# A change to a kernel

A Trainium2 kernel in Tile for eight cores. Each change is traced through the code before it is run; then its result is given, and at the end why.

## The inputs

From the reference program:

~~~python
kernel_name = 'mk_conv_seq_d1_conv_nhwc512_0f6552'
_drawn_inputs = setup_float32
def setup_float32(seed: int = 0):
    np.random.seed(seed)
    _w = jnp.asarray
    def _rec_inputs():
        import jax
        import jax.numpy as jnp
        _gk = jax.random.key(0)
        x = -0.0001748 + 1 * jax.random.normal(jax.random.fold_in(_gk, 1), (16, 30, 30, 512), jnp.float32)
        return x
    x = _rec_inputs()
    def _L0_conv_setup():
        import jax, jax.numpy as jnp
        import numpy as np
        D_MODEL = 512
        NUM_HEADS = 8
        BIAS_SIZE = 2 * 30 - 1
        LN_EPS = 1e-05
        def _spatial_bias_matrix(spatial_bias, H, W):
            idx = jnp.arange(H * W)
            hh, ww = (idx // W, idx % W)
            dist = jnp.abs(hh[:, None] - hh[None, :]) + jnp.abs(ww[:, None] - ww[None, :])
            return spatial_bias[:, 0][dist]
        key = jax.random.key(0)
        ks = jax.random.split(key, 12)
        d = D_MODEL
        s = 1.0 / np.sqrt(d)
        inp = {'x': jax.random.normal(ks[0], (16, 30, 30, d), dtype=jnp.float32), 'wq': jax.random.normal(ks[1], (d, d), dtype=jnp.float32) * s, 'bq': jnp.zeros((d,), jnp.float32), 'wk': jax.random.normal(ks[2], (d, d), dtype=jnp.float32) * s, 'bk': jnp.zeros((d,), jnp.float32), 'wv': jax.random.normal(ks[3], (d, d), dtype=jnp.float32) * s, 'bv': jnp.zeros((d,), jnp.float32), 'wo': jax.random.normal(ks[4], (d, d), dtype=jnp.float32) * s, 'bo': jnp.zeros((d,), jnp.float32), 'ln_gamma': jnp.ones((d,), jnp.float32), 'ln_beta': jnp.zeros((d,), jnp.float32), 'spatial_bias': jax.random.normal(ks[5], (BIAS_SIZE, BIAS_SIZE), dtype=jnp.float32) * 0.02}
        return inp
    _L0_conv_all = _L0_conv_setup()
    _L0_conv_in = {k: v for k, v in _L0_conv_all.items() if k in ('wq', 'bq', 'wk', 'bk', 'wv', 'bv', 'wo', 'bo', 'ln_gamma', 'ln_beta', 'spatial_bias', )}
    del _L0_conv_all
    return {
        "x": x,
        "L0_conv_wq": _L0_conv_in["wq"],
        "L0_conv_bq": _L0_conv_in["bq"],
        "L0_conv_wk": _L0_conv_in["wk"],
        "L0_conv_bk": _L0_conv_in["bk"],
        "L0_conv_wv": _L0_conv_in["wv"],
        "L0_conv_bv": _L0_conv_in["bv"],
        "L0_conv_wo": _L0_conv_in["wo"],
        "L0_conv_bo": _L0_conv_in["bo"],
        "L0_conv_ln_gamma": _L0_conv_in["ln_gamma"],
        "L0_conv_ln_beta": _L0_conv_in["ln_beta"],
        "L0_conv_spatial_bias": _L0_conv_in["spatial_bias"],
    }
def setup_float32(seed=0):
    import zlib
    import numpy as np
    out = dict(_drawn_inputs(seed))
    spreads = {'L0_conv_bq': (0.0, 0.8),
     'L0_conv_bk': (0.0, 2.0),
     'L0_conv_bv': (0.0, 0.1),
     'L0_conv_bo': (0.0, 0.1),
     'L0_conv_ln_gamma': (1.0, 0.2),
     'L0_conv_ln_beta': (0.0, 0.1)}
    factors = {'L0_conv_spatial_bias': 39.002}
    for name, (base, spread) in spreads.items():
        noise = np.random.default_rng([zlib.crc32(name.encode()), seed]).standard_normal(out[name].shape)
        drawn = base * np.exp(spread * noise) if base else spread * noise
        out[name] = jnp.asarray(drawn.astype(out[name].dtype))
    for name, factor in factors.items():
        out[name] = (out[name] * factor).astype(out[name].dtype)
    return out
def setup_inputs():
    return {k: jnp.asarray(v).astype(jnp.bfloat16) for k, v in setup_float32(0).items()}
~~~

## The kernel

This version passes the check below.

~~~python
import numpy as np
import concourse.bass as bass
import concourse.masks as masks
from concourse import mybir
from concourse.libnrt import ArmIdentity, get_dma_mask_from_physical
ACT = mybir.ActivationFunctionType
OP = mybir.AluOpType
BF = mybir.dt.bfloat16
F32 = mybir.dt.float32
EPS = 1e-5
NTOK, D, NKT, G = 900, 512, 7, 30
CN = 450
QT = [(0, 128), (128, 128), (256, 128), (384, 66)]
CH = [[(0, 450, QT), (450, 450, QT)],
      [(q, 128, [(0, 128)]) for q in range(0, 768, 128)] + [(q, 66, [(0, 66)]) for q in (768, 834)]]
XT = [[(q0 + t, m) for q0, _, tiles in CH[b] for t, m in tiles] for b in range(2)]
PIECES = [(0, 0, 0, 4), (0, 1, 0, 4)] + [(1, c, 0, 1) for c in range(8)]
def kt_groups(n):
    g = 512 // n
    return [list(range(k, min(k + g, NKT))) for k in range(0, NKT, g)]
def piece_rows(b, c, t0, t1):
    q0, _, tiles = CH[b][c]
    n = sum(m for _, m in tiles[t0:t1])
    return b * NTOK + q0 + tiles[t0][0], n
def input_shard_spec():
    return {"x": (("core_a", "core_b", "hbm"), None, None, None)}
def _rank_table():
    arms = [ArmIdentity(k, n=128) for k in range(128)]
    return {a.logical: a for a in arms}
def kernel(tc, ins, outs):
    nc = tc.nc
    x = ins["x"][:].rearrange("b h w d -> (b h w) d")
    out = outs[0][:].rearrange("b h w d -> (b h w) d")
    W = {n: ins[f"L0_conv_w{n}"] for n in "qkvo"}
    B = {n: ins[f"L0_conv_b{n}"] for n in "qkvo"}
    sbias = ins["L0_conv_spatial_bias"]
    by_rank = _rank_table()
    PE, DVE, ACTE, POOL, SP = nc.tensor, nc.vector, nc.scalar, nc.gpsimd, nc.sync
    import contextlib
    with contextlib.ExitStack() as es:
        cst = es.enter_context(tc.tile_pool(name="cst", bufs=1))
        ppool = es.enter_context(tc.tile_pool(name="pp", bufs=24))
        wk2 = es.enter_context(tc.tile_pool(name="wk2", bufs=2))
        wk3 = es.enter_context(tc.tile_pool(name="wk3", bufs=3))
        ps_sc = es.enter_context(tc.tile_pool(name="ps_sc", bufs=2, space=bass.MemoryType.PSUM))
        ps_m = es.enter_context(tc.tile_pool(name="ps_m", bufs=4, space=bass.MemoryType.PSUM))
        dr = es.enter_context(tc.tile_pool(name="dr", bufs=1, space=bass.MemoryType.DRAM))
        land = [dr.tile([8, piece_rows(*p)[1], D], BF, name=f"land{i}", addr_space="Local")
                for i, p in enumerate(PIECES)]
        HT = dr.tile([G, 59 * G], BF, name="HT", addr_space="Local")
        xn = [cst.tile([128, 8, D], BF, name=f"xn{b}") for b in range(2)]
        wt = {n: cst.tile([128, 4, D], BF, name=f"w{n}") for n in "qkvo"}
        z = cst.tile([G, G], BF, name="z")
        ACTE.dma_start(out=z[:], in_=bass.AP(sbias, 0, [[59, G], [59, G]]))
        def load_x(b, eng):
            for i, n in ((0, 3), (3, 1), (4, 3), (7, 1)) if b == 0 else ((0, 6), (6, 1), (7, 1)):
                r0 = b * NTOK + XT[b][i][0]
                m = XT[b][i][1]
                eng.dma_start(out=xn[b][:m, i:i + n, :], in_=x[r0:r0 + n * m, :].rearrange("(t p) d -> p t d", p=m))
        load_x(0, SP)
        def load_w(n, eng, c0=0, c1=D):
            eng.dma_start(out=wt[n][:, :, c0:c1], in_=W[n][:, c0:c1].rearrange("(t p) o -> p t o", p=128))
        load_w("k", ACTE, 0, 128)
        load_w("q", ACTE, 0, 128)
        load_w("k", ACTE, 128)
        load_w("q", ACTE, 128)
        warm = cst.tile([128, 512], BF, name="warm")
        DVE.memset(warm[:], 0.0)
        dummy = cst.tile([128, 1], F32, name="dummy")
        ACTE.activation(dummy[:], warm[:, 0:1], ACT.Exp)
        ident = cst.tile([128, 128], BF, name="ident")
        masks.make_identity(nc, ident[:])
        perm = cst.tile([G, 59], BF, name="perm")
        POOL.memset(perm[:], 0.0)
        for sgn in (1, -1):
            POOL.affine_select(out=perm[:], in_=perm[:], compare_op=OP.not_equal, fill=1.0,
                               base=-29 * sgn, pattern=[[sgn, 59]], channel_multiplier=-1)
        bc = {}
        def bcast(name, src, eng):
            t = cst.tile([128, D], BF, name=name)
            eng.dma_start(out=t[:], in_=bass.AP(src, 0, [[0, 128], [1, D]]))
            bc[name] = t
        mask = cst.tile([32, 8], F32, name="mask")
        POOL.memset(mask[:], 1.0)
        POOL.affine_select(out=mask[:], in_=mask[:], compare_op=OP.is_ge, fill=0.0,
                           base=0, pattern=[[-4, 8]], channel_multiplier=1)
        POOL.affine_select(out=mask[:], in_=mask[:], compare_op=OP.is_ge, fill=0.0,
                           base=3, pattern=[[4, 8]], channel_multiplier=-1)
        neghalf = cst.tile([128, 1], F32, name="neghalf")
        POOL.memset(neghalf[:], -0.5)
        bqk = {}
        for n in "kq":
            raw = cst.tile([128, 4], BF, name=f"b{n}r")
            POOL.dma_start(out=raw[:], in_=B[n][:].rearrange("(t p) -> p t", p=128))
            bqk[n] = raw
        bcast("bv", B["v"], POOL)
        for n in "kq":
            raw = bqk[n]
            bqk[n] = cst.tile([128, 4], F32, name=f"b{n}f")
            POOL.tensor_copy(bqk[n][:], raw[:])
        E = cst.tile([128, NKT, NTOK], BF, name="E")
        EL = cst.tile([32, NTOK], BF, name="EL")
        hta = HT[:]
        def bias_table():
            zp = ps_m.tile([59, G], F32, name="m")
            PE.matmul(zp[:], perm[:], z[:], start=True, stop=True)
            r = cst.tile([59, 59], BF, name="rtab")
            ACTE.activation(r[:, 29:59], zp[:], ACT.Exp)
            DVE.tensor_copy(bass.AP(r[:].tensor, r[:].offset + 28, [list(r[:].ap[0]), [-1, 29]]), r[:, 30:59])
            hm = cst.tile([59, G, G], BF, name="hm")
            DVE.tensor_copy(hm[:], bass.AP(r[:].tensor, r[:].offset + 29, [list(r[:].ap[0]), [-1, G], [1, G]]))
            load_w("v", SP)
            SP.dma_start(out=bass.AP(hta.tensor, hta.offset, [[G, 59], [59 * G, G], [1, G]]), in_=hm[:])
            for t in (0, 4, 1, 5, 2, 6, 3):
                eng = SP if t < 4 else POOL
                k, end = t * 128, t * 128 + 128
                while k < end:
                    kh, kw = divmod(k, G)
                    n = min(G - kw, end - k)
                    eng.dma_start(
                        out=E[k - t * 128:k - t * 128 + n, t, :],
                        in_=bass.AP(hta.tensor, hta.offset + kw * 59 * G + (29 - kh) * G, [[59 * G, n], [1, NTOK]]))
                    k += n
            for h in range(8):
                SP.dma_start(out=EL[4 * h:4 * h + 4, :],
                             in_=bass.AP(hta.tensor, hta.offset + 26 * 59 * G, [[59 * G, 4], [1, NTOK]]))
            load_x(1, SP)
            bcast("bo", B["o"], SP)
            load_w("o", SP)
            bcast("ga", ins["L0_conv_ln_gamma"], SP)
            bcast("be", ins["L0_conv_ln_beta"], SP)
        xT = [cst.tile([128, 4, NTOK], BF, name=f"xT{b}") for b in range(2)]
        QTt = [[cst.tile([128, NTOK], BF, name=f"Q{b}{j}") for j in range(4)] for b in range(2)]
        KTt = [[cst.tile([128, NTOK], BF, name=f"K{b}{j}") for j in range(4)] for b in range(2)]
        V = [cst.tile([128, NKT, 8, 66], BF, name=f"V{b}") for b in range(2)]
        VL = [cst.tile([128, 8, 66], BF, name=f"VL{b}") for b in range(2)]
        KL = [cst.tile([128, 4, 128], BF, name=f"KL{b}") for b in range(2)]
        PL = [cst.tile([128, NTOK], BF, name=f"PL{b}") for b in range(2)]
        R = cst.tile([128, 40, 8], F32, name="R")
        for b in range(2):
            POOL.memset(KL[b][:], 0.0)
            POOL.memset(VL[b][:], 0.0)
            POOL.memset(V[b][:, :, :, 64:65], 1.0)
            POOL.memset(PL[b][:], 0.0)
        POOL.memset(R[:], 1.0)
        clock, waiting = [0], []
        def later(steps, fn, *a):
            waiting.append((clock[0] + steps, len(waiting), fn, a))
        def step():
            clock[0] += 1
            for w in sorted([w for w in waiting if w[0] <= clock[0]], key=lambda w: w[:2]):
                waiting.remove(w)
                w[2](*w[3])
        def t_x(b, i):
            q0, p = XT[b][i]
            ps = ps_m.tile([128, 4, 128], BF, name="m")
            for d in range(4):
                PE.transpose(ps[:, d, :p], xn[b][:p, i, 128 * d:128 * d + 128], ident[:p, :p])
            o = xT[b][:, :, q0:q0 + p]
            if b == 0 and i % 2:
                later(1, ACTE.copy, o, ps[:, :, :p])
            else:
                later(1, DVE.tensor_copy, o, ps[:, :, :p])
        def add_bo(b, i):
            p = XT[b][i][1]
            POOL.tensor_tensor(xn[b][:p, i, :], xn[b][:p, i, :], bc["bo"][:p, :], OP.add)
        def proj(b, n, j, h):
            dst = (QTt if n == "q" else KTt)[b][j]
            ps = ps_m.tile([128, 512], F32, name="m")
            for d in range(4):
                PE.matmul(ps[:, :CN], wt[n][:, d, 128 * j:128 * j + 128], xT[b][:, d, h * CN:h * CN + CN],
                          start=d == 0, stop=d == 3)
            o = dst[:, h * CN:h * CN + CN]
            if n == "q" or b + j > 0:
                later(1, lambda: ACTE.activation(o, ps[:, :CN], ACT.Identity, bias=bqk[n][:, j:j + 1]))
            else:
                later(1, lambda: DVE.tensor_scalar(o, ps[:, :CN], bqk[n][:, j:j + 1], None, OP.add))
            if n == "k" and h == 1:
                for e in range(2):
                    later(3, POOL.tensor_copy, KL[b][64 * e:64 * e + 64, j, 8 * j + 4 * e:8 * j + 4 * e + 4],
                          dst[64 * e:64 * e + 64, 896:900])
        bvv = bc["bv"][:].rearrange("p (h d) -> p h d", h=8)
        def vproj(b, t):
            ps = ps_m.tile([128, 512], F32, name="m")
            for d in range(4):
                PE.matmul(ps[:], xT[b][:, d, 128 * t:128 * t + 128], wt["v"][:, d, :], start=d == 0, stop=d == 3)
            later(1, DVE.tensor_tensor, V[b][:, t, :, 0:64], ps[:].rearrange("p (h d) -> p h d", h=8), bvv, OP.add)
        xl = {}
        def xrep(b):
            xl[b] = cst.tile([128, 4, 32, 4], BF, name="xl")
            POOL.tensor_copy(xl[b][:], xT[b][:, :, 896:900].unsqueeze(2).to_broadcast([128, 4, 32, 4]))
        def vleft(b):
            ps = ps_m.tile([128, 512], F32, name="m")
            for d in range(4):
                PE.matmul(ps[:], xl[b][:, d, :, :].rearrange("p a b -> p (a b)"), wt["v"][:, d, :], start=d == 0, stop=d == 3)
            tmp = cst.tile([32, 8, 64], F32, name="vltmp")
            def evac():
                DVE.tensor_tensor(tmp[:], ps[0:32, :].rearrange("p (h d) -> p h d", h=8), bvv[0:32], OP.add)
                DVE.tensor_tensor(VL[b][0:32, :, 0:64], tmp[:], mask[:].unsqueeze(2).to_broadcast([32, 8, 64]), OP.mult)
                DVE.tensor_copy(VL[b][0:32, :, 64:65], mask[:].unsqueeze(2))
            later(1, evac)
        def sleft(b, c):
            ps = ps_m.tile([128, 512], F32, name="m")
            for j in range(4):
                PE.matmul(ps[:, :CN], KL[b][:, j, :], QTt[b][j][:, c * CN:c * CN + CN], start=j == 0, stop=j == 3)
            p = PL[b][:, c * CN:c * CN + CN]
            later(1, lambda: ACTE.activation(p[0:32, :], ps[0:32, :CN], ACT.Exp, scale=0.125))
            later(3, DVE.tensor_tensor, p[0:32, :], p[0:32, :], EL[:, c * CN:c * CN + CN], OP.mult)
        P = {}
        def score(u, ks):
            b, c, j = u
            q0, n, _ = CH[b][c]
            nk = len(ks)
            ps = ps_sc.tile([128, 2, 512], F32, name="sc")
            p = ppool.tile([128, 2, 512], BF, name="P")
            for i, k in enumerate(ks):
                P[u, k] = (p, i * n)
                for h in range(2):
                    PE.matmul(ps[:, h, i * n:i * n + n], KTt[b][j][64 * h:64 * h + 64, 128 * k:128 * k + 128],
                              QTt[b][j][64 * h:64 * h + 64, q0:q0 + n], start=True, stop=True)
            ACTE.activation(p[:, :, :nk * n], ps[:, :, :nk * n], ACT.Exp, scale=0.125)
            on_pool = c < 6 and ks[0] == 4 if nk > 1 else ks[0] in (2, 5)
            eng = POOL if on_pool else DVE
            if nk == 1:
                return (eng.tensor_tensor, p[:, :, :n], p[:, :, :n],
                        E[:, ks[0], q0:q0 + n].unsqueeze(1).to_broadcast([128, 2, n]), OP.mult)
            pv = p[:, :, :nk * n].rearrange("p h (k q) -> p h k q", k=nk)
            return (eng.tensor_tensor, pv, pv,
                    E[:, ks[0]:ks[0] + nk, q0:q0 + n].unsqueeze(1).to_broadcast([128, 2, nk, n]), OP.mult)
        ctx = {}
        ctxT = {}
        def av(u, half):
            b, c, j = u
            cq0, n, tiles = CH[b][c]
            if half == 0:
                ctx[u] = wk3.tile([128, 4, 128], BF, name="ctx")
            pst = ps_m.tile([128, 512], F32, name="m")
            ps = pst[:, 0:260].rearrange("p (a h d) -> p a h d", a=2, h=2)
            mine = tiles[2 * half:2 * half + 2]
            for qi, (q0, m) in enumerate(mine):
                PE.matmul(ps[:m, qi, :, :], PL[b][:, cq0 + q0:cq0 + q0 + m], VL[b][:, 2 * j:2 * j + 2, 0:65],
                          start=qi == 0, stop=False, skip_group_check=True)
            for qi, (q0, m) in enumerate(mine):
                for h in range(2):
                    for kt in range(NKT):
                        p, o = P[u, kt]
                        PE.matmul(ps[:m, qi, h, :], p[:, h, o + q0:o + q0 + m], V[b][:, kt, 2 * j + h, 0:65],
                                  start=False, stop=kt == NKT - 1, skip_group_check=True)
            rr = R[:, units.index(u), 4 * half:4 * half + 4].rearrange("p (a h) -> p a h", a=2)
            if len(mine) == 2 and mine[1][1] == 128:
                groups = [(0, 2, 128)]
            else:
                groups = [(a, a + 1, m) for a, (_, m) in enumerate(mine)]
            def evac():
                for a0, a1, m in groups:
                    DVE.reciprocal(rr[:m, a0:a1, :], ps[:m, a0:a1, :, 64])
                    DVE.tensor_tensor(
                        ctx[u][:m, 2 * half + a0:2 * half + a1, :].rearrange("p a (h d) -> p a h d", h=2),
                        ps[:m, a0:a1, :, 0:64],
                        rr[:m, a0:a1, :].unsqueeze(3).to_broadcast([m, a1 - a0, 2, 64]), OP.mult)
            later(1, evac)
        def ctr(u):
            b, c, j = u
            _, n, tiles = CH[b][c]
            if (b, c) not in ctxT:
                ctxT[b, c] = wk2.tile([128, 4, CN if len(tiles) > 1 else 128], BF, name="ctxT" if len(tiles) > 1 else "ctxTs")
            ps = ps_m.tile([128, 512], BF, name="m")
            for qt, (q0, m) in enumerate(tiles):
                PE.transpose(ps[:, q0:q0 + m], ctx[u][:m, qt, :], ident[:m, :m])
            later(1, DVE.tensor_copy, ctxT[b, c][:, j, :n], ps[:, :n])
        O = {}
        def oproj(b, c, qt):
            cq0, _, tiles = CH[b][c]
            q0, m = tiles[qt]
            i = [t for t, _ in XT[b]].index(cq0 + q0)
            if qt == 0:
                O[b, c] = (cst.tile([128, 4, D], BF, name=f"o{b}{c}") if len(tiles) > 1
                           else wk3.tile([128, 1, D], BF, name="o1"))
            ps = ps_m.tile([128, 512], F32, name="m")
            for j in range(4):
                PE.matmul(ps[:m, :], ctxT[b, c][:, j, q0:q0 + m], wt["o"][:, j, :], start=j == 0, stop=j == 3)
            st = wk3.tile([128, 6], F32, name="st")
            mv = wk3.tile([128, 2], F32, name="mv")
            rs = wk3.tile([128, 2], F32, name="rs")
            rt = wk3.tile([128, D], F32, name="rt")
            yt = wk3.tile([128, D], BF, name="yt")
            later(1, DVE.tensor_tensor, rt[:m, :], ps[:m, :], xn[b][:m, i, :], OP.add)
            def stats():
                DVE.bn_stats(st[:m, :], rt[:m, :])
                DVE.bn_aggr(mv[:m, :], st[:m, :])
                POOL.tensor_scalar(rs[:m, 0:1], mv[:m, 1:2], EPS, None, OP.add)
                POOL.tensor_tensor(rs[:m, 0:1], rs[:m, 0:1], neghalf[:m, :], OP.pow)
                POOL.tensor_scalar(rs[:m, 1:2], mv[:m, 0:1], rs[:m, 0:1], -1.0, OP.mult, OP.mult)
            def norm():
                ACTE.activation(yt[:m, :], rt[:m, :], ACT.Identity, bias=rs[:m, 1:2], scale=rs[:m, 0:1])
            def scale():
                DVE.tensor_tensor(yt[:m, :], yt[:m, :], bc["ga"][:m, :], OP.mult)
                DVE.tensor_tensor(O[b, c][:m, qt, :], yt[:m, :], bc["be"][:m, :], OP.add)
            later(2, stats)
            later(5, norm)
            later(7, scale)
        outk = out.rearrange("(k r) d -> k r d", k=8)
        def send(cc, i):
            b, c, t0, t1 = PIECES[i]
            o = O[b, c]
            r0, n = piece_rows(*PIECES[i])
            parts, at = [], 0
            nf = sum(1 for _, m in CH[b][c][2][t0:t1] if m == 128)
            if nf:
                parts.append((0, nf * 128, o[:, t0:t0 + nf, :]))
            if nf < t1 - t0:
                parts.append((nf * 128, 66, o[:66, t1 - 1, :]))
            def rows(ap, n):
                return ap.rearrange("(t p) d -> p t d", p=128) if n >= 128 else ap
            for arm in tc.SwitchCoreId([mybir.EngineType.Pool, mybir.EngineType.SP], n=128):
                rank = arm.logical % 8
                base = arm.logical - rank
                if rank == 0:
                    if i == 0:
                        cc.wait_entry_barrier(synchronizes=[l[:] for l in land])
                    for p0, pn, src in parts:
                        SP.dma_start(out=rows(out[r0 + p0:r0 + p0 + pn, :], pn), in_=src)
                    cnt = sum(len(parts) *
                              get_dma_mask_from_physical(by_rank[base + k].pa.phys, arm.pa.phys).bit_count()
                              for k in range(1, 8))
                    cc.wait_inc(cc.sems[i], cnt, acquire=[land[i][:]])
                    SP.dma_start(out=outk[1:8, r0:r0 + n, :], in_=land[i][1:8, :, :])
                else:
                    dst = by_rank[base].pa
                    kw = dict(remote_sem=cc.sems[i], pid=dst.pnc, routing_id=dst.rid,
                              dma_engine_mask=get_dma_mask_from_physical(arm.pa.phys, dst.phys))
                    for p0, pn, src in parts:
                        cc.remote_dma(rows(land[i][rank, p0:p0 + pn, :], pn), src, **kw)
        units = [(b, c, j) for b in range(2) for c in range(len(CH[b])) for j in range(4)]
        kts = [(u, k) for u in units for k in kt_groups(CH[u[0]][u[1]][1])]
        bursts = [kts[i:i + 2] for i in range(0, len(kts), 2)]
        unit_start, unit_end = {}, {}
        for i, bu in enumerate(bursts):
            for u, k in bu:
                unit_start.setdefault(u, i)
                unit_end[u] = i
        with tc.collective(replica_groups=[list(range(8))], shared_outs=[l[:] for l in land], sems=len(PIECES)) as cc:
            with tc.manual_schedule(engines={mybir.EngineType.PE, mybir.EngineType.DVE, mybir.EngineType.Activation,
                                                  mybir.EngineType.Pool, mybir.EngineType.SP}):
                wp = ps_m.tile([128, 512], F32, name="m")
                for i in range(8):
                    PE.matmul(wp[:], warm[:, 0:128], warm[:], start=True, stop=True)
                for i in range(4):
                    t_x(0, i)
                    step()
                step()
                bias_table()
                for i in range(4, 8):
                    t_x(0, i)
                    step()
                for n, h in (("k", 0), ("q", 0), ("k", 1), ("q", 1)):
                    proj(0, n, 0, h)
                    step()
                xrep(0)
                F = []
                def add(name, dl, cost, pre, fn, *a):
                    F.append((dl, len(F), name, cost, pre, fn, a))
                for j in range(1, 4):
                    for n in "kq":
                        for h in range(2):
                            add((n, 0, j, h), unit_start[(0, 0, j)] - 2, 0.95, [], proj, 0, n, j, h)
                for b in range(2):
                    first = 2 if b == 0 else unit_start[(1, 0, 0)] - 2
                    for t in range(NKT):
                        add(("v", b, t), first + t * (1 if b == 0 else 0.7), 1.08, [(("x", b, 7), 2)], vproj, b, t)
                    if b:
                        add(("xl", b), first - 3, 0.0, [(("x", b, 7), 2)], xrep, b)
                    add(("vl", b), first + (6.5 if b == 0 else 4), 1.08, [(("xl", b), 2)], vleft, b)
                for i in range(8):
                    add(("x", 1, i), unit_start[(0, 1, 1)] + i / 4, 0.27, [(("u", (0, 0, 1)), 2)], t_x, 1, i)
                for j in range(4):
                    for n in "kq":
                        for h in range(2):
                            add((n, 1, j, h), unit_start[(1, 0, j)] - 4 + j, 0.95, [(("x", 1, 7), 2)], proj, 1, n, j, h)
                for b in range(2):
                    for c in range(2):
                        for i in range(4):
                            add(("bo", b, 4 * c + i), unit_start[(0, 0, 3) if b == 0 else (0, 1, 2)] + 2 * (4 * c + i), 0.0,
                                [(("x", b, 7), 2), (("u", (0, 0, 2)), 2)], add_bo, b, 4 * c + i)
                        pre = [((n, b, j, 1), 2) for n in "kq" for j in range(4)]
                        add(("sl", b, c), (unit_end[(0, c, 0)] + (4 if c == 0 else -2)) if b == 0 else unit_start[(1, 0, 3)] + c, 0.95, pre, sleft, b, c)
                nb = len(bursts)
                OPDL = {(0, 0): unit_end[(0, 0, 3)] + 9, (0, 1): unit_end[(0, 1, 3)] + 8}
                for ui, u in enumerate(units):
                    b, c, j = u
                    tiles = CH[b][c][2]
                    big = len(tiles) > 1
                    dl = unit_end[u] + (7 if big else 5 if c < 2 else 3)
                    q0, n, _ = CH[b][c]
                    pre = [(("u", u), 2)] + [(("sl", b, h), 3) for h in range(2) if q0 < h * CN + CN and q0 + n > h * CN] + [
                        (("v", b, NKT - 1), 2), (("vl", b), 2)]
                    nh = (len(tiles) + 1) // 2
                    for h in range(nh):
                        add(("av", u, h), dl + 0.1 * h, 1.1 if big else 0.55, pre, av, u, h)
                    add(("ct", u), dl + (1.2 if big else 0.8), 0.27 if big else 0.1,
                        [(("av", u, nh - 1), 1)], ctr, u)
                    if j == 3:
                        for qt in range(len(tiles)):
                            odl = OPDL[b, c] + 2 * qt if big else dl + 1
                            add(("op", b, c, qt), odl, 1.08, [(("ct", (b, c, jj)), 1) for jj in range(4)],
                                oproj, b, c, qt)
                        for i, (pb, pc, t0, t1) in enumerate(PIECES):
                            if (pb, pc) == (b, c):
                                add(("send", i), (OPDL[b, c] + 2 * t1 - 1.5) if big else dl + 1.1, 0.0,
                                    [(("op", b, c, t1 - 1), 0)], later, 8, send, cc, i)
                F.sort()
                early = sum(f[3] for f in F if f[0] < 32)
                emitted = {("x", 0, 7): -9, ("xl", 0): -9, ("k", 0, 0, 1): -9, ("q", 0, 0, 1): -9}
                complete = set(emitted)
                done = 0.0
                def ready(f, i):
                    return all(p in complete and (i is None or emitted[p] + lag <= i) for p, lag in f[4])
                def run(f, i):
                    F.remove(f)
                    before = list(waiting)
                    f[5](*f[6])
                    emitted[f[2]] = i
                    new = [w[0] - clock[0] for w in waiting if w not in before]
                    if new:
                        later(max(new), complete.add, f[2])
                    else:
                        complete.add(f[2])
                    if f[3]:
                        step()
                        if mults and mults[0][0] <= i:
                            multiply()
                    return f[3]
                mults = []
                def multiply():
                    _, u, end, m = mults.pop(0)
                    m[0](*m[1:])
                    if end:
                        complete.add(("u", u))
                for i, bu in enumerate(bursts):
                    done0 = done
                    for u, k in bu:
                        mults.append((i + (3 if i < 2 else 2 if i < 5 else 1), u, NKT - 1 in k, score(u, k)))
                        if NKT - 1 in k:
                            emitted["u", u] = i
                    step()
                    while F:
                        due = next((f for f in F if f[0] <= i and ready(f, None)), None)
                        cand = next((f for f in F if ready(f, i)), None)
                        if due is not None:
                            done += run(due, i)
                        elif cand is not None and (done < early * (i + 1) / 32 if i < 30 else done < done0 + 2.2):
                            done += run(cand, i)
                        else:
                            break
                    while mults and mults[0][0] <= i:
                        multiply()
                    print("BURST", i, round(done - done0, 2))
                while mults:
                    multiply()
                while F:
                    f = next((f for f in F if ready(f, None)), None)
                    if f is None:
                        step()
                    else:
                        run(f, nb + 9)
                while waiting:
                    step()
~~~

## The check

Each version is built for the chip and then run in the instruction-level simulator with its race detector on. The run must end, and the outputs must be finite and agree with the reference within bounds. A version can fail by a data race, a semaphore race, a deadlock, NaN or inf, wrong values, a read of memory that it has not written, or a refusal by the build. The simulator fills memory that was never written with NaN and refuses most reads of bytes that still belong to an earlier tile. Tile gives a tile its slot at its first write; tiles of one tag take their slots in the order in which the code first writes them, while other ready work may be reordered; a deadlock over slots is found when the kernel is built.

## Change 1, to the kernel above

~~~diff
--- before.py
+++ after.py
@@ -42,6 +42,7 @@
         ppool = es.enter_context(tc.tile_pool(name="pp", bufs=24))
         wk2 = es.enter_context(tc.tile_pool(name="wk2", bufs=2))
         wk3 = es.enter_context(tc.tile_pool(name="wk3", bufs=3))
+        wk8 = es.enter_context(tc.tile_pool(name="wk8", bufs=8))
         ps_sc = es.enter_context(tc.tile_pool(name="ps_sc", bufs=2, space=bass.MemoryType.PSUM))
         ps_m = es.enter_context(tc.tile_pool(name="ps_m", bufs=4, space=bass.MemoryType.PSUM))
         dr = es.enter_context(tc.tile_pool(name="dr", bufs=1, space=bass.MemoryType.DRAM))
@@ -233,7 +234,7 @@
             b, c, j = u
             cq0, n, tiles = CH[b][c]
             if half == 0:
-                ctx[u] = wk3.tile([128, 4, 128], BF, name="ctx")
+                ctx[u] = wk3.tile([128, 4, 128], BF, name="ctx") if len(tiles) > 1 else wk8.tile([128, 1, 128], BF, name="ctxs")
             pst = ps_m.tile([128, 512], F32, name="m")
             ps = pst[:, 0:260].rearrange("p (a h d) -> p a h d", a=2, h=2)
             mine = tiles[2 * half:2 * half + 2]
@@ -263,19 +264,16 @@
             b, c, j = u
             _, n, tiles = CH[b][c]
             if (b, c) not in ctxT:
-                ctxT[b, c] = wk2.tile([128, 4, CN if len(tiles) > 1 else 128], BF, name="ctxT" if len(tiles) > 1 else "ctxTs")
+                ctxT[b, c] = (wk2.tile([128, 4, CN], BF, name="ctxT") if len(tiles) > 1
+                                 else wk3.tile([128, 4, 128], BF, name="ctxTs"))
             ps = ps_m.tile([128, 512], BF, name="m")
             for qt, (q0, m) in enumerate(tiles):
                 PE.transpose(ps[:, q0:q0 + m], ctx[u][:m, qt, :], ident[:m, :m])
             later(1, DVE.tensor_copy, ctxT[b, c][:, j, :n], ps[:, :n])
-        O = {}
         def oproj(b, c, qt):
             cq0, _, tiles = CH[b][c]
             q0, m = tiles[qt]
             i = [t for t, _ in XT[b]].index(cq0 + q0)
-            if qt == 0:
-                O[b, c] = (cst.tile([128, 4, D], BF, name=f"o{b}{c}") if len(tiles) > 1
-                           else wk3.tile([128, 1, D], BF, name="o1"))
             ps = ps_m.tile([128, 512], F32, name="m")
             for j in range(4):
                 PE.matmul(ps[:m, :], ctxT[b, c][:, j, q0:q0 + m], wt["o"][:, j, :], start=j == 0, stop=j == 3)
@@ -288,6 +286,7 @@
             def stats():
                 DVE.bn_stats(st[:m, :], rt[:m, :])
                 DVE.bn_aggr(mv[:m, :], st[:m, :])
+            def rstd():
                 POOL.tensor_scalar(rs[:m, 0:1], mv[:m, 1:2], EPS, None, OP.add)
                 POOL.tensor_tensor(rs[:m, 0:1], rs[:m, 0:1], neghalf[:m, :], OP.pow)
                 POOL.tensor_scalar(rs[:m, 1:2], mv[:m, 0:1], rs[:m, 0:1], -1.0, OP.mult, OP.mult)
@@ -295,14 +294,15 @@
                 ACTE.activation(yt[:m, :], rt[:m, :], ACT.Identity, bias=rs[:m, 1:2], scale=rs[:m, 0:1])
             def scale():
                 DVE.tensor_tensor(yt[:m, :], yt[:m, :], bc["ga"][:m, :], OP.mult)
-                DVE.tensor_tensor(O[b, c][:m, qt, :], yt[:m, :], bc["be"][:m, :], OP.add)
+                DVE.tensor_tensor(xn[b][:m, i, :], yt[:m, :], bc["be"][:m, :], OP.add)
             later(2, stats)
-            later(5, norm)
-            later(7, scale)
+            later(4, rstd)
+            later(7, norm)
+            later(9, scale)
         outk = out.rearrange("(k r) d -> k r d", k=8)
         def send(cc, i):
             b, c, t0, t1 = PIECES[i]
-            o = O[b, c]
+            o = xn[b][:, [t for t, _ in XT[b]].index(CH[b][c][0] + CH[b][c][2][0][0]):, :]
             r0, n = piece_rows(*PIECES[i])
             parts, at = [], 0
             nf = sum(1 for _, m in CH[b][c][2][t0:t1] if m == 128)
@@ -390,24 +390,24 @@
                     b, c, j = u
                     tiles = CH[b][c][2]
                     big = len(tiles) > 1
-                    dl = unit_end[u] + (7 if big else 5 if c < 2 else 3)
+                    dl = unit_end[u] + (7 if big else 6)
                     q0, n, _ = CH[b][c]
-                    pre = [(("u", u), 2)] + [(("sl", b, h), 3) for h in range(2) if q0 < h * CN + CN and q0 + n > h * CN] + [
+                    pre = [(("u", u), 2 if big else 4)] + [(("sl", b, h), 3) for h in range(2) if q0 < h * CN + CN and q0 + n > h * CN] + [
                         (("v", b, NKT - 1), 2), (("vl", b), 2)]
                     nh = (len(tiles) + 1) // 2
                     for h in range(nh):
                         add(("av", u, h), dl + 0.1 * h, 1.1 if big else 0.55, pre, av, u, h)
-                    add(("ct", u), dl + (1.2 if big else 0.8), 0.27 if big else 0.1,
-                        [(("av", u, nh - 1), 1)], ctr, u)
+                    add(("ct", u), dl + (1.2 if big else 3), 0.27 if big else 0.1,
+                        [(("av", u, nh - 1), 1 if big else 2)], ctr, u)
                     if j == 3:
                         for qt in range(len(tiles)):
-                            odl = OPDL[b, c] + 2 * qt if big else dl + 1
-                            add(("op", b, c, qt), odl, 1.08, [(("ct", (b, c, jj)), 1) for jj in range(4)],
+                            odl = OPDL[b, c] + 2 * qt if big else dl + 5
+                            add(("op", b, c, qt), odl, 1.08, [(("ct", (b, c, jj)), 1 if big else 2) for jj in range(4)],
                                 oproj, b, c, qt)
                         for i, (pb, pc, t0, t1) in enumerate(PIECES):
                             if (pb, pc) == (b, c):
-                                add(("send", i), (OPDL[b, c] + 2 * t1 - 1.5) if big else dl + 1.1, 0.0,
-                                    [(("op", b, c, t1 - 1), 0)], later, 8, send, cc, i)
+                                add(("send", i), (OPDL[b, c] + 2 * t1 - 1.5) if big else dl + 5.1, 0.0,
+                                    [(("op", b, c, t1 - 1), 0)], later, 12, send, cc, i)
                 F.sort()
                 early = sum(f[3] for f in F if f[0] < 32)
                 emitted = {("x", 0, 7): -9, ("xl", 0): -9, ("k", 0, 0, 1): -9, ("q", 0, 0, 1): -9}
~~~

### Trace

1. Hunks in order.
- Pool `wk8` (bufs 8) is added in SBUF.
- `av`: small units take `ctxs` [128,1,128] from `wk8`; big units keep `ctx` [128,4,128] in `wk3`.
- `ctr`: `ctxTs` moves from `wk2` (2 slots) to `wk3` (3 slots), same shape.
- `oproj`: the `O` tiles `o00`, `o01` and `o1` go.
- `stats` loses its three POOL lines to a new `rstd`.
- `scale` now writes `xn[b][:m, i, :]`; lags become 2, 4, 7, 9.
- `send` reads a slice of `xn`.
- Unit loop: small deadlines and lags grow; `later, 8` becomes `later, 12`.

2. Space. `wk8` adds 8*256 = 2048 bytes and `ctxTs` one more slot of 1024. Removed are two 4096-byte tiles and 3*1024 for `o1`. The footprint falls.

3. Shapes of `ctxs`. A small unit has one tile, so `nh` = 1, `half` = 0, `groups` is `[(0, 1, m)]`, and the write covers `2 * half + 0 : 1`, which fits. `ctr` reads `ctx[u][:m, qt, :]` with `qt` = 0, and m is 128 or 66 in both places. Every byte read was written.

4. Indices of `send`. `XT[0]` starts at 0,128,256,384,450,578,706,834. Piece 0 gives offset 0 and piece 1 looks up 450, giving 4. With `nf` = 3, the parts are `o[:, 0:3, :]` and `o[:66, 3, :]`; for piece 1 these are `xn` columns 4..6 and 7. `oproj` finds the same `i` from `cq0 + q0`. For b = 1, chunk c gives index c; the last two have m = 66, `nf` = 0, and read `o[:66, 0, :]`. Sizes match `piece_rows`.

5. Does overwriting `xn` destroy something still wanted? Its readers are `t_x`, `add_bo` and the residual add. The residual add is at lag 1 of the same `oproj`, `scale` at lag 9. The transposes precede any score of that batch. `add_bo` is not a prerequisite of `op`, so order rests on deadlines: `bo` (0,3) has 10+6 = 16 against op (0,0,0) at 22; `bo` (0,7) has 24 against 35; `bo` (1,i) has 21+2i, at most 35, against at least 28+3+6+5 = 42. Its prerequisites are met well before, and `F` is searched in deadline order, so each add is emitted first. Tile orders these accesses across engines.

6. Is `xn` finished when sent? `run` adds an op to `complete` only after `later(max(new), ...)`, that is 9 steps, and `send` then waits 12 more. The DMA is therefore emitted after `scale`, and Tile puts the read-after-write wait on it. Nothing writes that column later, so no write waits on the outgoing data.

7. `rstd` on POOL reads `mv` from DVE `bn_aggr` at lag 2, and `norm` reads `rs` on ACT at lag 7. Operands are SBUF F32 [m,1], as before. The three POOL lines stay in the same partitions, so the GpSimd core-skew hazard in the Trainium skill (a core reading another core's partitions) does not arise.

8. Slots in `wk3`. `mv` lives lag 2 to 4, `rs` 4 to 7, `yt` 7 to 9, `rt` 1 to 7. With ops at s, s+1, s+2, s+3, `yt` 4 is at s+10 after `scale` 1 at s+9, and `mv` 4 at s+5 after s+4. `rs` 4 at s+7 ties with `norm` 1 on another engine. `rt` 4 is at s+4 and needs `norm` 1 at s+7. Can DVE, held there, hold up ACT?

9. The fillers emitted before `norm` 1 are at clocks s+4, s+5, s+6. `ps_m` has 4 slots; these take those of the ops at s, s+1, s+2, whose adds precede `rt` 4 on DVE. So PE is not blocked for banks. Score matmuls need `ps_sc` (freed by ACT) and K and Q, and their Exp on ACT needs P slots (freed by an `av` many bursts earlier); the batch-1 projections evacuate on ACT. The remaining route is a filler such as an `av` or `ct` reading a DVE product emitted after `rt` 4. Small `av` prefers lag 4 on its unit and small `ct` lag 2, while `multiply` runs one burst after its score; such products lie before `rt` 4. POOL's `rstd` 1 needs only `stats` 1, ahead of `rt` 4. Likely no cycle closes.

10. How tight are the ops anyway? Deadlines for (0,0) are 22,24,26,28, with batch-1 projections and `av` (0,1,0) between. For (0,1) they are 35,37,39,41, mixed with small `av` fillers; from burst 30 on the limit `done0 + 2.2` admits at most three ops per burst that are not yet due (due ones run without it). Four ops inside the window would be unusual.

11. `ctxs`, 8 slots. A middle unit ending at burst e has `av` by e+6 and `ct` by e+9: about four live. At the tail, chunks 6 and 7 hold eight units with ends 52,52,53,53,54,54,55,55. `ct` (1,6,0) has deadline 61, equal to `av` (1,7,3) but a smaller index, so it goes first once complete. Even eight live at once fit.

12. `ctxTs`, 3 slots. `ct` (1,7,0), deadline 54+9 = 63, needs op (1,4), deadline 47+11 = 58, emitted before. Earlier chunks are four bursts apart.

13. P pool of 24. Bursts 28 to 51 write two tiles each, so a slot returns after 12 bursts; small `av` is due after 6. Big units keep +7: unit 7 starts at 24, must be read before 36, due 34.

14. Barrier order. Piece 0 is due at 28.5, pieces 1 and 2 at 41.5 and 42.1, so `cc.wait_entry_barrier` is still emitted first. Semaphore counts use unchanged `parts`, with equal lengths on both sides.

15. Forecast. The riskiest new access is the in-place result in `xn`; it closes by the lag 1 add before `scale`, and by `complete` preceding `send`. The longer life of `rt` is the second risk, closed by the slot count of step 9. A pass is expected.

Verdict before the run: it passes the check (chance of passing: 86 in 100).

### Result

The version passed the check.

## Why change 1 passed

A near version deadlocked:

~~~text
concourse.bass_interp.DeadlockException: Deadlock detected!
Tile ctx_4269 (needed by I-4288, InstTensorTensor from kernel.py::257) is waiting for a slot of tag 'ctx' (without tag= or offset=, a tile's tag is its name) of pool 'wk3' (bufs=3); all of that tag's slots are held by ctx_4206, ctx_4225, ctx_4250.
Tile m_4494 (needed by I-4495, InstMatmult from kernel.py::269) is waiting for a slot of tag 'm' (without tag= or offset=, a tile's tag is its name) of pool 'ps_m' (bufs=4); all of that tag's slots are held by m_4270, m_4289, m_4454, m_4475.
If the tiles on a line above must be live at the same time, raise bufs= for their tag or give some of them another tag.
[cut]
~~~

From that version to this one (the hunks that bear on the fault; 3 others are left out):

~~~diff
--- before.py
+++ after.py
@@ -43,4 +43,5 @@
         wk2 = es.enter_context(tc.tile_pool(name="wk2", bufs=2))
         wk3 = es.enter_context(tc.tile_pool(name="wk3", bufs=3))
+        wk8 = es.enter_context(tc.tile_pool(name="wk8", bufs=8))
         ps_sc = es.enter_context(tc.tile_pool(name="ps_sc", bufs=2, space=bass.MemoryType.PSUM))
         ps_m = es.enter_context(tc.tile_pool(name="ps_m", bufs=4, space=bass.MemoryType.PSUM))
@@ -234,5 +235,5 @@
             cq0, n, tiles = CH[b][c]
             if half == 0:
-                ctx[u] = wk3.tile([128, 4, 128], BF, name="ctx")
+                ctx[u] = wk3.tile([128, 4, 128], BF, name="ctx") if len(tiles) > 1 else wk8.tile([128, 1, 128], BF, name="ctxs")
             pst = ps_m.tile([128, 512], F32, name="m")
             ps = pst[:, 0:260].rearrange("p (a h d) -> p a h d", a=2, h=2)
~~~

Splitting attention output from its transpose is the weak place. `ctr` now has deadline `dl + 3` and lag 2, so in batch 1, at about one unit per burst from 28 to 51, `av` is due three bursts ahead of `ctr` and about three or four small `ctx` tiles are live; from burst 52 two units end per burst, and more can be live. Whether the near version had these same lags is not printed. A tile takes its slot at its first write, the DVE multiply in `evac`; only the PE transposes in `ctr` release it.

The near version kept small units on tag 'ctx' of 'wk3' (bufs=3). The message shows it: ctx_4269, needed by I-4288 (the `evac` multiply), waits while ctx_4206, ctx_4225 and ctx_4250 hold all three slots. On the PE side a transpose in `ctr` (I-4495) waits for m_4494, whose four slots are held, m_4270 probably by the `av` that the stalled `evac` must drain. DVE waits for PE and PE for a bank that likely only DVE can free. Which work holds m_4289, m_4454 and m_4475 is not printed.

The passing version gives small units `wk8.tile([128, 1, 128], BF, name="ctxs")` with eight slots, so `evac` does not stall there. Big units keep 'ctx'. The deciding rule, slots per tag taken at first write, comes from the stated check and the message.

On a chip. No chip run of this version is shown, and a pass in the simulator leaves that open.

The trace in hindsight. Step 11 decided it: it counted live `ctxs` against eight slots, with the right ends, deadlines 61 and 61, and order by index. Step 15 ranked the in-place `xn` result and the life of `rt` above it; the near run shows the `ctx` slots were the place that broke. One number is incomplete: step 13's "due 34" holds for half 0 of unit 7 only; half 1 has 34.1, first due in burst 35, still before 36. The counts of step 11 recompute. The pass settles the doubts on `rt`, `ctxTs` and the overwritten `xn` for the simulator. Step 9's closing of the cycle argued about likely neighbours rather than listing the emitted order.

To carry over. When a software-pipelined schedule lengthens the lag between a tile's first write and its last read, recount how many tiles of that tag are live per unit rate and compare with `bufs`, checking whether the releasing engine can itself wait on the writing one.
